# A change to a kernel

A Trainium2 kernel in Tile for eight cores. Each change is traced through the code before it is run; then its result is given, and at the end why.

## The inputs

From the reference program:

~~~python
kernel_name = 'mk_xattn_seq_d1_seqx_r4_9772ff'
~~~

The reference program's inputs, by name, type and shape, before any split over the cores:

~~~text
x: bfloat16 [16, 256, 256]
ctx_768: bfloat16 [16, 256, 192]
L0_xattn_ln1_g: bfloat16 [256]
L0_xattn_ln1_b: bfloat16 [256]
L0_xattn_ln2_g: bfloat16 [256]
L0_xattn_ln2_b: bfloat16 [256]
L0_xattn_ln3_g: bfloat16 [256]
L0_xattn_ln3_b: bfloat16 [256]
L0_xattn_sa_wq: bfloat16 [256, 1024]
L0_xattn_sa_wk: bfloat16 [256, 1024]
L0_xattn_sa_wv: bfloat16 [256, 1024]
L0_xattn_sa_wo: bfloat16 [1024, 256]
L0_xattn_sa_bo: bfloat16 [256]
L0_xattn_ca_wq: bfloat16 [256, 1024]
L0_xattn_ca_wk: bfloat16 [192, 1024]
L0_xattn_ca_wv: bfloat16 [192, 1024]
L0_xattn_ca_wo: bfloat16 [1024, 256]
L0_xattn_ca_bo: bfloat16 [256]
L0_xattn_ff_w1: bfloat16 [256, 2048]
L0_xattn_ff_b1: bfloat16 [2048]
L0_xattn_ff_w2: bfloat16 [1024, 256]
L0_xattn_ff_b2: bfloat16 [256]
~~~

## The kernel

This version passes the check below.

~~~python
from concourse import mybir
import concourse.bass as bass
from concourse.masks import make_identity
BF = mybir.dt.bfloat16
F32 = mybir.dt.float32
ALU = mybir.AluOpType
ACT = mybir.ActivationFunctionType
CORES = ("core_a", "core_b", "hbm")
P = 128
NB = 2
H = 16
EPS = 1e-5
def input_shard_spec():
    return {"x": (CORES, None, None), "ctx_768": (CORES, None, None)}
def kernel(tc, ins, outs):
    nc = tc.nc
    out = outs[0]
    g = lambda n: ins["L0_xattn_" + n]
    with (
        tc.sbuf_pool(name="const", bufs=1) as cst,
        tc.sbuf_pool(name="work", bufs=2) as wk,
        tc.psum_pool(name="psS", bufs=2) as psS,
        tc.psum_pool(name="psO", bufs=2) as psO,
        tc.psum_pool(name="psP", bufs=2) as psP,
    ):
        x = ins["x"]
        xt = []
        for b in range(NB):
            t = cst.tile([P, 2, 256], BF, name=f"x{b}")
            nc.sync.dma_start(out=t[:], in_=x[b].rearrange("(p j) d -> p j d", j=2))
            xt.append(t)
        vecs = cst.tile([28, 128], BF, name="vecs")
        r = 0
        for n in ("ln1_g", "ln1_b", "ln2_g", "ln2_b", "ln3_g", "ln3_b"):
            nc.scalar.dma_start(out=vecs[r : r + 2, :], in_=g(n)[:].rearrange("(c p) -> c p", p=128))
            r += 2
        nc.scalar.dma_start(out=vecs[12:28, :], in_=g("ff_b1")[:].rearrange("(c p) -> c p", p=128))
        def loadw(name, k, c, n):
            t = cst.tile([k, c, n], BF, name=name)
            nc.sync.dma_start(out=t[:], in_=g(name)[:, :].rearrange("(c k) n -> k c n", k=k))
            return t
        sa_wq = loadw("sa_wq", 128, 2, 1024)
        sa_wk = loadw("sa_wk", 128, 2, 1024)
        sa_wv = loadw("sa_wv", 128, 2, 1024)
        ct = []
        for b in range(NB):
            t = cst.tile([P, 2, 192], BF, name=f"c{b}")
            nc.sync.dma_start(out=t[:], in_=ins["ctx_768"][b].rearrange("(p j) d -> p j d", j=2))
            ct.append(t)
        ca_wk = loadw("ca_wk", 96, 2, 1024)
        ca_wv = loadw("ca_wv", 96, 2, 1024)
        sa_wo = loadw("sa_wo", 128, 8, 256)
        ca_wq = loadw("ca_wq", 128, 2, 1024)
        ca_wo = loadw("ca_wo", 128, 8, 256)
        ff_w1 = loadw("ff_w1", 128, 2, 2048)
        ff_w2 = loadw("ff_w2", 128, 8, 256)
        bias = {}
        for n in ("sa_bo", "ca_bo", "ff_b2"):
            t = cst.tile([P, 256], BF, name=n)
            nc.gpsimd.dma_start(out=t[:], in_=g(n)[:].unsqueeze(0).broadcast_to([P, 256]))
            bias[n] = t
        ident = cst.tile([P, P], BF, name="ident")
        make_identity(nc, ident[:])
        mhalf = cst.tile([P, 2], F32, name="mhalf")
        nc.gpsimd.memset(mhalf[:], -0.5)
        pv = psP.tile([P, 28], BF, name="pv", tag="pp")
        nc.tensor.transpose(pv[:], vecs[:], ident[:28, :28])
        vc = cst.tile([P, 28], F32, name="vc")
        nc.vector.tensor_copy(vc[:], pv[:])
        lng = lambda i, c: vc[:, 4 * i + c : 4 * i + c + 1]
        lnb = lambda i, c: vc[:, 4 * i + 2 + c : 4 * i + 3 + c]
        def layernorm_T(i, xin):
            st = wk.tile([P, 2, 6], F32, name="st")
            mv = wk.tile([P, 2, 2], F32, name="mv")
            for j in range(2):
                nc.vector.bn_stats(st[:, j, :], xin[:, j, :])
                nc.vector.bn_aggr(mv[:, j, :], st[:, j, :])
            ve = wk.tile([P, 2], F32, name="ve")
            nc.gpsimd.tensor_scalar(ve[:], mv[:, :, 1], EPS, None, ALU.add)
            rs = wk.tile([P, 2], F32, name="rs")
            nc.gpsimd.tensor_tensor(rs[:], ve[:], mhalf[:], ALU.pow)
            z = wk.tile([P, 2, 256], BF, name="z")
            pt = psP.tile([P, 2, 256], BF, name="pt", tag="pp")
            for j in range(2):
                nc.vector.tensor_scalar(z[:, j, :], xin[:, j, :], mv[:, j, 0:1], rs[:, j : j + 1], ALU.subtract, ALU.mult)
                for c in range(2):
                    nc.tensor.transpose(pt[:, c, j * 128 : (j + 1) * 128], z[:, j, c * 128 : (c + 1) * 128], ident[:])
            hT = wk.tile([P, 2, 256], BF, name="hT")
            for c in range(2):
                nc.vector.tensor_scalar(hT[:, c, :], pt[:, c, :], lng(i, c), lnb(i, c), ALU.mult, ALU.add)
            return hT
        evi = [0]
        def evac(o, i):
            evi[0] += 1
            if evi[0] % 3 == 0:
                nc.scalar.copy(o, i)
            else:
                nc.vector.tensor_copy(o, i)
        def projT(w, hT, name):
            o = wk.tile([P, 8, 256], BF, name=name)
            for m2 in range(4):
                ps = psP.tile([P, 2, 256], F32, name="ps", tag="pp")
                for mm in range(2):
                    m = m2 * 2 + mm
                    for c in range(2):
                        nc.tensor.matmul(ps[:, mm, :], w[:, c, m * 128 : (m + 1) * 128], hT[:, c, :], start=c == 0, stop=c == 1)
                evac(o[:, m2 * 2 : m2 * 2 + 2, :], ps[:])
            return o
        def projV(w, hT, name):
            o = wk.tile([P, 2, H, 65], BF, name=name)
            nc.gpsimd.memset(o[:, :, :, 64:65], 1.0)
            for kt in range(2):
                for hf in range(2):
                    ps = psP.tile([P, 8, 64], F32, name="ps", tag="pp")
                    for c in range(2):
                        nc.tensor.matmul(ps[:], hT[:, c, kt * 128 : (kt + 1) * 128], w[:, c, hf * 512 : (hf + 1) * 512], start=c == 0, stop=c == 1)
                    evac(o[:, kt, hf * 8 : (hf + 1) * 8, 0:64], ps[:])
            return o
        def attention(qT, kT, v):
            oT = wk.tile([P, 8, 256], BF, name="oT")
            for hp in range(8):
                s = psS.tile([P, 2, 2, 256], F32, name="s")
                for kt in range(2):
                    for j in range(2):
                        r = slice(64 * j, 64 * j + 64)
                        nc.tensor.matmul(s[:, j, kt, :], kT[r, hp, kt * 128 : (kt + 1) * 128], qT[r, hp, :], start=True, stop=True)
                p = wk.tile([P, 2, 2, 256], BF, name="p", bufs=3)
                nc.scalar.activation(p[:], s[:], ACT.Exp, scale=0.125)
                o = psO.tile([P, 2, 2, 65], F32, name="o")
                for qt in range(2):
                    for j in range(2):
                        for kt in range(2):
                            nc.tensor.matmul(o[:, qt, j, :], p[:, j, kt, qt * 128 : (qt + 1) * 128], v[:, kt, 2 * hp + j, :], start=kt == 0, stop=kt == 1)
                rec = wk.tile([P, 2, 2, 1], F32, name="rec")
                nc.vector.reciprocal(rec[:], o[:, :, :, 64:65])
                on = wk.tile([P, 2, 2, 64], BF, name="on", bufs=3)
                nc.vector.tensor_tensor(on[:], o[:, :, :, 0:64], rec[:].broadcast_to([P, 2, 2, 64]), ALU.mult)
                pt = psP.tile([P, 2, 128], BF, name="pt2", tag="pp")
                for qt in range(2):
                    nc.tensor.transpose(pt[:, qt, :], on[:, qt].rearrange("p a b -> p (a b)"), ident[:])
                nc.vector.tensor_copy(oT[:, hp, :], pt[:].rearrange("p a b -> p (a b)"))
            return oT
        def outproj(oT, w, res, name):
            ps = psP.tile([P, 2, 256], F32, name="ps", tag="pp")
            for qt in range(2):
                for c in range(8):
                    nc.tensor.matmul(ps[:, qt, :], oT[:, c, qt * 128 : (qt + 1) * 128], w[:, c, :], start=c == 0, stop=c == 7)
            o = wk.tile([P, 2, 256], F32, name=name)
            nc.vector.tensor_tensor(o[:], ps[:], res[:], ALU.add)
            return o
        def addbias(xin, b, name):
            o = wk.tile([P, 2, 256], F32, name=name)
            nc.gpsimd.tensor_tensor(o[:], xin[:], b[:].unsqueeze(1).broadcast_to([P, 2, 256]), ALU.add)
            return o
        def transpose_ctx(b):
            cT = wk.tile([96, 2, 256], BF, name="cT")
            pt = psP.tile([96, 2, 256], BF, name="pt", tag="pp")
            for j in range(2):
                for c in range(2):
                    nc.tensor.transpose(pt[:, c, j * 128 : (j + 1) * 128], ct[b][:, j, c * 96 : (c + 1) * 96], ident[:])
            nc.vector.tensor_copy(cT[:], pt[:])
            return cT
        fin = cst.tile([P, 4, 256], BF, name="fin")
        hT = [layernorm_T(0, xt[b]) for b in range(NB)]
        xb = [addbias(xt[b], bias["sa_bo"], "xb") for b in range(NB)]
        q = [None] * 2
        k = [None] * 2
        v = [None] * 2
        k2 = [None] * 2
        v2 = [None] * 2
        x1 = [None] * 2
        for b in range(NB):
            q[b] = projT(sa_wq, hT[b], "q")
            k[b] = projT(sa_wk, hT[b], "k")
            v[b] = projV(sa_wv, hT[b], "v")
        for b in range(NB):
            oT = attention(q[b], k[b], v[b])
            cT = transpose_ctx(b)
            k2[b] = projT(ca_wk, cT, "k2")
            v2[b] = projV(ca_wv, cT, "v2")
            x1[b] = outproj(oT, sa_wo, xb[b], "x1")
        for b in range(NB):
            h2 = layernorm_T(1, x1[b])
            xb1 = addbias(x1[b], bias["ca_bo"], "xb")
            q2 = projT(ca_wq, h2, "q")
            oT = attention(q2, k2[b], v2[b])
            x2 = outproj(oT, ca_wo, xb1, "x2")
            h3 = layernorm_T(2, x2)
            xb2 = addbias(x2, bias["ff_b2"], "xb")
            u = wk.tile([P, 8, 256], BF, name="u")
            for m in range(8):
                ps = psP.tile([P, 2, 256], F32, name="ps", tag="pp")
                for t in range(2):
                    mm = m + 8 * t
                    for c in range(2):
                        nc.tensor.matmul(ps[:, t, :], ff_w1[:, c, mm * 128 : (mm + 1) * 128], h3[:, c, :], start=c == 0, stop=c == 1)
                ge = wk.tile([P, 256], BF, name="ge")
                nc.scalar.activation(ge[:], ps[:, 1, :], ACT.Gelu, bias=vc[:, 20 + m : 21 + m])
                nc.vector.scalar_tensor_tensor(u[:, m, :], ps[:, 0, :], vc[:, 12 + m : 13 + m], ge[:], ALU.add, ALU.mult)
            ps = psP.tile([P, 2, 256], F32, name="ps", tag="pp")
            for qt in range(2):
                for c in range(8):
                    nc.tensor.matmul(ps[:, qt, :], u[:, c, qt * 128 : (qt + 1) * 128], ff_w2[:, c, :], start=c == 0, stop=c == 7)
            nc.vector.tensor_tensor(fin[:, 2 * b : 2 * b + 2, :], ps[:], xb2[:], ALU.add)
        every = cst.tile([P, 8, 1024], BF, name="every")
        with tc.collective(replica_groups=[list(range(8))], shared_outs=[every[:]], sems=1) as cc:
            (recv,) = cc.sems
            inc = cc.remote_dma_broadcast_einops(every[:], fin[:].rearrange("p a b -> p (a b)"), remote_sem=recv, repeat="R p f -> S p R f")
            cc.wait_inc(recv, inc, acquire=[every[:]])
        for b in range(NB):
            nc.sync.dma_start(
                out=out[:, :, :].rearrange("(r b) (p j) d -> b p r (j d)", b=2, j=2)[b],
                in_=every[:, :, b * 512 : (b + 1) * 512],
            )
~~~

## The check

Each version is built for the chip and then run in the instruction-level simulator with its race detector on. The run must end, and the outputs must be finite and agree with the reference within bounds. A version can fail by a data race, a semaphore race, a deadlock, NaN or inf, wrong values, a read of memory that it has not written, or a refusal by the build. The simulator fills memory that was never written with NaN and refuses most reads of bytes that still belong to an earlier tile. Tile gives a tile its slot at its first write; tiles of one tag take their slots in the order in which the code first writes them, while other ready work may be reordered; a deadlock over slots is found when the kernel is built.

## Change 1, to the kernel above

~~~diff
--- before.py
+++ after.py
@@ -10,205 +10,325 @@
 NB = 2
 H = 16
 EPS = 1e-5
+NWARM = 10
 def input_shard_spec():
     return {"x": (CORES, None, None), "ctx_768": (CORES, None, None)}
 def kernel(tc, ins, outs):
     nc = tc.nc
-    out = outs[0]
-    g = lambda n: ins["L0_xattn_" + n]
     with (
         tc.sbuf_pool(name="const", bufs=1) as cst,
         tc.sbuf_pool(name="work", bufs=2) as wk,
         tc.psum_pool(name="psS", bufs=2) as psS,
-        tc.psum_pool(name="psO", bufs=2) as psO,
+        tc.psum_pool(name="psO", bufs=1) as psO,
         tc.psum_pool(name="psP", bufs=2) as psP,
+        tc.manual_schedule(engines={mybir.EngineType.PE}),
     ):
-        x = ins["x"]
-        xt = []
+        emit(tc, nc, ins, outs[0], cst, wk, psS, psO, psP)
+def emit(tc, nc, ins, out, cst, wk, psS, psO, psP):
+    g = lambda n: ins["L0_xattn_" + n]
+    x = ins["x"]
+    vec1 = cst.tile([4, 128], BF, name="vec1")
+    vec2 = cst.tile([24, 128], BF, name="vec2")
+    def loadv(t, r, n, k):
+        nc.scalar.dma_start(out=t[r : r + k, :], in_=g(n)[:].rearrange("(c p) -> c p", p=128))
+    xt = [cst.tile([P, 2, 256], BF, name=f"x{b}") for b in range(NB)]
+    ct = [cst.tile([P, 2, 192], BF, name=f"c{b}") for b in range(NB)]
+    def loadx(b):
+        nc.sync.dma_start(out=xt[b][:], in_=x[b].rearrange("(p j) d -> p j d", j=2))
+    def loadc(b):
+        nc.sync.dma_start(out=ct[b][:], in_=ins["ctx_768"][b].rearrange("(p j) d -> p j d", j=2))
+    def loadw(name, k, c, n):
+        t = cst.tile([k, c, n], BF, name=name)
+        nc.sync.dma_start(out=t[:], in_=g(name)[:, :].rearrange("(c k) n -> k c n", k=k))
+        return t
+    loadx(0)
+    loadv(vec1, 0, "ln1_g", 2)
+    loadv(vec1, 2, "ln1_b", 2)
+    sa_wq = loadw("sa_wq", 128, 2, 1024)
+    sa_wk = loadw("sa_wk", 128, 2, 1024)
+    sa_wv = loadw("sa_wv", 128, 2, 1024)
+    loadx(1)
+    for i, n in enumerate(("ln2_g", "ln2_b", "ln3_g", "ln3_b")):
+        loadv(vec2, 2 * i, n, 2)
+    loadv(vec2, 8, "ff_b1", 16)
+    sa_wo = loadw("sa_wo", 128, 8, 256)
+    loadc(0)
+    loadc(1)
+    ca_wk = loadw("ca_wk", 96, 2, 1024)
+    ca_wv = loadw("ca_wv", 96, 2, 1024)
+    ca_wq = loadw("ca_wq", 128, 2, 1024)
+    ca_wo = loadw("ca_wo", 128, 8, 256)
+    ff_w1 = loadw("ff_w1", 128, 2, 2048)
+    ff_w2 = loadw("ff_w2", 128, 8, 256)
+    ident = cst.tile([P, P], BF, name="ident")
+    make_identity(nc, ident[:])
+    mhalf = cst.tile([P, 2], F32, name="mhalf")
+    nc.gpsimd.memset(mhalf[:], -0.5)
+    bias = {}
+    for n in ("sa_bo", "ca_bo", "ff_b2"):
+        t = cst.tile([P, 256], BF, name=n)
+        nc.gpsimd.dma_start(out=t[:], in_=g(n)[:].unsqueeze(0).broadcast_to([P, 256]))
+        bias[n] = t
+    warm = cst.tile([P, 512], BF, name="warm")
+    nc.vector.memset(warm[:], 0.0)
+    for _ in range(NWARM):
+        pw = psP.tile([P, 512], F32, name="pw", tag="pp")
+        nc.tensor.matmul(pw[:], warm[:, :128], warm[:], start=True, stop=True)
+    def vec_cols(t, n, name):
+        pv = psP.tile([P, n], BF, name="pv", tag="pp")
+        nc.tensor.transpose(pv[:], t[:], ident[:n, :n])
+        c = cst.tile([P, n], F32, name=name)
+        nc.vector.tensor_copy(c[:], pv[:])
+        return c
+    vcs = {}
+    def lngb(i, c):
+        t, o = (vcs[1], 0) if i == 0 else (vcs[2], 4 * (i - 1))
+        return t[:, o + c : o + c + 1], t[:, o + 2 + c : o + 3 + c]
+    def ln_stats(i, b, xin):
+        st = wk.tile([P, 2, 6], F32, name="st")
+        mv = wk.tile([P, 2, 2], F32, name="mv")
+        ve = wk.tile([P, 2], F32, name="ve")
+        rs = wk.tile([P, 2], F32, name="rs")
+        z = wk.tile([P, 2, 256], BF, name="z")
+        for j in range(2):
+            nc.vector.bn_stats(st[:, j, :], xin[:, j, :])
+            nc.vector.bn_aggr(mv[:, j, :], st[:, j, :])
+        nc.gpsimd.tensor_scalar(ve[:], mv[:, :, 1], EPS, None, ALU.add)
+        nc.gpsimd.tensor_tensor(rs[:], ve[:], mhalf[:], ALU.pow)
+        for j in range(2):
+            nc.vector.tensor_scalar(z[:, j, :], xin[:, j, :], mv[:, j, 0:1], rs[:, j : j + 1], ALU.subtract, ALU.mult)
+        return z
+    def ln_T(i, b, z):
+        pt = psP.tile([P, 2, 256], BF, name="pt", tag="pp")
+        for j in range(2):
+            for c in range(2):
+                nc.tensor.transpose(pt[:, c, j * 128 : (j + 1) * 128], z[:, j, c * 128 : (c + 1) * 128], ident[:])
+        hT = cst.tile([P, 2, 256], BF, name=f"hT{i}{b}")
+        for c in range(2):
+            gc, bc = lngb(i, c)
+            nc.vector.tensor_scalar(hT[:, c, :], pt[:, c, :], gc, bc, ALU.mult, ALU.add)
+        return hT
+    evi = [0]
+    def evac(o, i):
+        evi[0] += 1
+        if evi[0] % 5 in (0, 2):
+            nc.vector.tensor_copy(o, i)
+        else:
+            nc.scalar.copy(o, i)
+    def unitT(w, hT, o, m2):
+        ps = psP.tile([P, 2, 256], F32, name="ps", tag="pp")
+        for mm in range(2):
+            m = m2 * 2 + mm
+            for c in range(2):
+                nc.tensor.matmul(ps[:, mm, :], w[:, c, m * 128 : (m + 1) * 128], hT[:, c, :], start=c == 0, stop=c == 1)
+        evac(o[:, m2 * 2 : m2 * 2 + 2, :], ps[:])
+    def unitV(w, hT, o, kt, hf):
+        ps = psP.tile([P, 8, 64], F32, name="ps", tag="pp")
+        for c in range(2):
+            nc.tensor.matmul(ps[:], hT[:, c, kt * 128 : (kt + 1) * 128], w[:, c, hf * 512 : (hf + 1) * 512], start=c == 0, stop=c == 1)
+        evac(o[:, kt, hf * 8 : (hf + 1) * 8, 0:64], ps[:])
+    def newv(name):
+        o = cst.tile([P, 2, H, 65], BF, name=name)
+        nc.gpsimd.memset(o[:, :, :, 64:65], 1.0)
+        return o
+    newq = lambda name: cst.tile([P, 8, 256], BF, name=name)
+    T = {}
+    for a in "sc":
         for b in range(NB):
-            t = cst.tile([P, 2, 256], BF, name=f"x{b}")
-            nc.sync.dma_start(out=t[:], in_=x[b].rearrange("(p j) d -> p j d", j=2))
-            xt.append(t)
-        vecs = cst.tile([28, 128], BF, name="vecs")
-        r = 0
-        for n in ("ln1_g", "ln1_b", "ln2_g", "ln2_b", "ln3_g", "ln3_b"):
-            nc.scalar.dma_start(out=vecs[r : r + 2, :], in_=g(n)[:].rearrange("(c p) -> c p", p=128))
-            r += 2
-        nc.scalar.dma_start(out=vecs[12:28, :], in_=g("ff_b1")[:].rearrange("(c p) -> c p", p=128))
-        def loadw(name, k, c, n):
-            t = cst.tile([k, c, n], BF, name=name)
-            nc.sync.dma_start(out=t[:], in_=g(name)[:, :].rearrange("(c k) n -> k c n", k=k))
-            return t
-        sa_wq = loadw("sa_wq", 128, 2, 1024)
-        sa_wk = loadw("sa_wk", 128, 2, 1024)
-        sa_wv = loadw("sa_wv", 128, 2, 1024)
-        ct = []
-        for b in range(NB):
-            t = cst.tile([P, 2, 192], BF, name=f"c{b}")
-            nc.sync.dma_start(out=t[:], in_=ins["ctx_768"][b].rearrange("(p j) d -> p j d", j=2))
-            ct.append(t)
-        ca_wk = loadw("ca_wk", 96, 2, 1024)
-        ca_wv = loadw("ca_wv", 96, 2, 1024)
-        sa_wo = loadw("sa_wo", 128, 8, 256)
-        ca_wq = loadw("ca_wq", 128, 2, 1024)
-        ca_wo = loadw("ca_wo", 128, 8, 256)
-        ff_w1 = loadw("ff_w1", 128, 2, 2048)
-        ff_w2 = loadw("ff_w2", 128, 8, 256)
-        bias = {}
-        for n in ("sa_bo", "ca_bo", "ff_b2"):
-            t = cst.tile([P, 256], BF, name=n)
-            nc.gpsimd.dma_start(out=t[:], in_=g(n)[:].unsqueeze(0).broadcast_to([P, 256]))
-            bias[n] = t
-        ident = cst.tile([P, P], BF, name="ident")
-        make_identity(nc, ident[:])
-        mhalf = cst.tile([P, 2], F32, name="mhalf")
-        nc.gpsimd.memset(mhalf[:], -0.5)
-        pv = psP.tile([P, 28], BF, name="pv", tag="pp")
-        nc.tensor.transpose(pv[:], vecs[:], ident[:28, :28])
-        vc = cst.tile([P, 28], F32, name="vc")
-        nc.vector.tensor_copy(vc[:], pv[:])
-        lng = lambda i, c: vc[:, 4 * i + c : 4 * i + c + 1]
-        lnb = lambda i, c: vc[:, 4 * i + 2 + c : 4 * i + 3 + c]
-        def layernorm_T(i, xin):
-            st = wk.tile([P, 2, 6], F32, name="st")
-            mv = wk.tile([P, 2, 2], F32, name="mv")
-            for j in range(2):
-                nc.vector.bn_stats(st[:, j, :], xin[:, j, :])
-                nc.vector.bn_aggr(mv[:, j, :], st[:, j, :])
-            ve = wk.tile([P, 2], F32, name="ve")
-            nc.gpsimd.tensor_scalar(ve[:], mv[:, :, 1], EPS, None, ALU.add)
-            rs = wk.tile([P, 2], F32, name="rs")
-            nc.gpsimd.tensor_tensor(rs[:], ve[:], mhalf[:], ALU.pow)
-            z = wk.tile([P, 2, 256], BF, name="z")
-            pt = psP.tile([P, 2, 256], BF, name="pt", tag="pp")
-            for j in range(2):
-                nc.vector.tensor_scalar(z[:, j, :], xin[:, j, :], mv[:, j, 0:1], rs[:, j : j + 1], ALU.subtract, ALU.mult)
-                for c in range(2):
-                    nc.tensor.transpose(pt[:, c, j * 128 : (j + 1) * 128], z[:, j, c * 128 : (c + 1) * 128], ident[:])
-            hT = wk.tile([P, 2, 256], BF, name="hT")
+            T["q", a, b] = newq(f"q{a}{b}")
+            T["k", a, b] = newq(f"k{a}{b}")
+            T["v", a, b] = newv(f"v{a}{b}")
+            T["oT", a, b] = newq(f"oT{a}{b}")
+    hT = {}
+    cT = {}
+    W = {("q", "s"): sa_wq, ("k", "s"): sa_wk, ("v", "s"): sa_wv, ("q", "c"): ca_wq, ("k", "c"): ca_wk, ("v", "c"): ca_wv}
+    def src(t, a, b):
+        if a == "s":
+            return hT[0, b]
+        return hT[1, b] if t == "q" else cT[b]
+    def QK(t, a, b, u):
+        return lambda: unitT(W[t, a], src(t, a, b), T[t, a, b], u)
+    def V(a, b, kt, hf):
+        return lambda: unitV(W["v", a], src("v", a, b), T["v", a, b], kt, hf)
+    def tr_ctx(b):
+        t = cst.tile([96, 2, 256], BF, name=f"cT{b}")
+        pt = psP.tile([96, 2, 256], BF, name="pt", tag="pp")
+        for j in range(2):
             for c in range(2):
-                nc.vector.tensor_scalar(hT[:, c, :], pt[:, c, :], lng(i, c), lnb(i, c), ALU.mult, ALU.add)
-            return hT
-        evi = [0]
-        def evac(o, i):
-            evi[0] += 1
-            if evi[0] % 3 == 0:
-                nc.scalar.copy(o, i)
-            else:
-                nc.vector.tensor_copy(o, i)
-        def projT(w, hT, name):
-            o = wk.tile([P, 8, 256], BF, name=name)
-            for m2 in range(4):
-                ps = psP.tile([P, 2, 256], F32, name="ps", tag="pp")
-                for mm in range(2):
-                    m = m2 * 2 + mm
-                    for c in range(2):
-                        nc.tensor.matmul(ps[:, mm, :], w[:, c, m * 128 : (m + 1) * 128], hT[:, c, :], start=c == 0, stop=c == 1)
-                evac(o[:, m2 * 2 : m2 * 2 + 2, :], ps[:])
-            return o
-        def projV(w, hT, name):
-            o = wk.tile([P, 2, H, 65], BF, name=name)
-            nc.gpsimd.memset(o[:, :, :, 64:65], 1.0)
+                nc.tensor.transpose(pt[:, c, j * 128 : (j + 1) * 128], ct[b][:, j, c * 96 : (c + 1) * 96], ident[:])
+        evac(t[:], pt[:])
+        cT[b] = t
+    def addbias(xin, b, name):
+        o = cst.tile([P, 2, 256], F32, name=name)
+        nc.gpsimd.tensor_tensor(o[:], xin[:], b[:].unsqueeze(1).broadcast_to([P, 2, 256]), ALU.add)
+        return o
+    res = {}
+    zt = {}
+    def outproj_half(a, b, qt):
+        w = sa_wo if a == "s" else ca_wo
+        if qt == 0:
+            T["x", a, b] = cst.tile([P, 2, 256], F32, name=f"x{a}{b}")
+        o = T["x", a, b]
+        ps = psP.tile([P, 256], F32, name="ps", tag="pp")
+        for c in range(8):
+            nc.tensor.matmul(ps[:], T["oT", a, b][:, c, qt * 128 : (qt + 1) * 128], w[:, c, :], start=c == 0, stop=c == 7)
+        nc.vector.tensor_tensor(o[:, qt, :], ps[:], res[a, b][:, qt, :], ALU.add)
+        if qt == 1:
+            i = 1 if a == "s" else 2
+            zt[i, b] = ln_stats(i, b, o)
+            res["c" if a == "s" else "f", b] = addbias(o, bias["ca_bo" if a == "s" else "ff_b2"], f"res{a}{b}")
+    def OP(a, b, qt):
+        return lambda: outproj_half(a, b, qt)
+    def LNT(i, b):
+        def f():
+            hT[i, b] = ln_T(i, b, zt[i, b])
+        return f
+    groups = [(a, b, gi) for a in "sc" for b in range(NB) for gi in range(4)]
+    ptiles = {}
+    otile = {}
+    def S(n):
+        a, b, gi = groups[n]
+        qT, kT = T["q", a, b], T["k", a, b]
+        ss = []
+        for i in range(2):
+            hp = 2 * gi + i
+            s = psS.tile([P, 2, 2, 256], F32, name="s")
             for kt in range(2):
-                for hf in range(2):
-                    ps = psP.tile([P, 8, 64], F32, name="ps", tag="pp")
-                    for c in range(2):
-                        nc.tensor.matmul(ps[:], hT[:, c, kt * 128 : (kt + 1) * 128], w[:, c, hf * 512 : (hf + 1) * 512], start=c == 0, stop=c == 1)
-                    evac(o[:, kt, hf * 8 : (hf + 1) * 8, 0:64], ps[:])
-            return o
-        def attention(qT, kT, v):
-            oT = wk.tile([P, 8, 256], BF, name="oT")
-            for hp in range(8):
-                s = psS.tile([P, 2, 2, 256], F32, name="s")
-                for kt in range(2):
-                    for j in range(2):
-                        r = slice(64 * j, 64 * j + 64)
-                        nc.tensor.matmul(s[:, j, kt, :], kT[r, hp, kt * 128 : (kt + 1) * 128], qT[r, hp, :], start=True, stop=True)
-                p = wk.tile([P, 2, 2, 256], BF, name="p", bufs=3)
-                nc.scalar.activation(p[:], s[:], ACT.Exp, scale=0.125)
-                o = psO.tile([P, 2, 2, 65], F32, name="o")
-                for qt in range(2):
-                    for j in range(2):
-                        for kt in range(2):
-                            nc.tensor.matmul(o[:, qt, j, :], p[:, j, kt, qt * 128 : (qt + 1) * 128], v[:, kt, 2 * hp + j, :], start=kt == 0, stop=kt == 1)
-                rec = wk.tile([P, 2, 2, 1], F32, name="rec")
-                nc.vector.reciprocal(rec[:], o[:, :, :, 64:65])
-                on = wk.tile([P, 2, 2, 64], BF, name="on", bufs=3)
-                nc.vector.tensor_tensor(on[:], o[:, :, :, 0:64], rec[:].broadcast_to([P, 2, 2, 64]), ALU.mult)
-                pt = psP.tile([P, 2, 128], BF, name="pt2", tag="pp")
-                for qt in range(2):
-                    nc.tensor.transpose(pt[:, qt, :], on[:, qt].rearrange("p a b -> p (a b)"), ident[:])
-                nc.vector.tensor_copy(oT[:, hp, :], pt[:].rearrange("p a b -> p (a b)"))
-            return oT
-        def outproj(oT, w, res, name):
-            ps = psP.tile([P, 2, 256], F32, name="ps", tag="pp")
+                for j in range(2):
+                    r = slice(64 * j, 64 * j + 64)
+                    nc.tensor.matmul(s[:, j, kt, :], kT[r, hp, kt * 128 : (kt + 1) * 128], qT[r, hp, :], start=True, stop=True)
+            ss.append(s)
+        for i in range(2):
+            p = wk.tile([P, 2, 2, 256], BF, name="p", bufs=4)
+            nc.scalar.activation(p[:], ss[i][:], ACT.Exp, scale=0.125)
+            ptiles[n, i] = p
+    def AV(n):
+        a, b, gi = groups[n]
+        v = T["v", a, b]
+        o = psO.tile([P, 2, 512], F32, name="o")
+        otile[n] = o
+        for i in range(2):
+            p = ptiles[n, i]
+            hp = 2 * gi + i
+            ov = o[:, i, 0:260].rearrange("p (a b c) -> p a b c", a=2, b=2)
             for qt in range(2):
-                for c in range(8):
-                    nc.tensor.matmul(ps[:, qt, :], oT[:, c, qt * 128 : (qt + 1) * 128], w[:, c, :], start=c == 0, stop=c == 7)
-            o = wk.tile([P, 2, 256], F32, name=name)
-            nc.vector.tensor_tensor(o[:], ps[:], res[:], ALU.add)
-            return o
-        def addbias(xin, b, name):
-            o = wk.tile([P, 2, 256], F32, name=name)
-            nc.gpsimd.tensor_tensor(o[:], xin[:], b[:].unsqueeze(1).broadcast_to([P, 2, 256]), ALU.add)
-            return o
-        def transpose_ctx(b):
-            cT = wk.tile([96, 2, 256], BF, name="cT")
-            pt = psP.tile([96, 2, 256], BF, name="pt", tag="pp")
-            for j in range(2):
-                for c in range(2):
-                    nc.tensor.transpose(pt[:, c, j * 128 : (j + 1) * 128], ct[b][:, j, c * 96 : (c + 1) * 96], ident[:])
-            nc.vector.tensor_copy(cT[:], pt[:])
-            return cT
-        fin = cst.tile([P, 4, 256], BF, name="fin")
-        hT = [layernorm_T(0, xt[b]) for b in range(NB)]
-        xb = [addbias(xt[b], bias["sa_bo"], "xb") for b in range(NB)]
-        q = [None] * 2
-        k = [None] * 2
-        v = [None] * 2
-        k2 = [None] * 2
-        v2 = [None] * 2
-        x1 = [None] * 2
-        for b in range(NB):
-            q[b] = projT(sa_wq, hT[b], "q")
-            k[b] = projT(sa_wk, hT[b], "k")
-            v[b] = projV(sa_wv, hT[b], "v")
-        for b in range(NB):
-            oT = attention(q[b], k[b], v[b])
-            cT = transpose_ctx(b)
-            k2[b] = projT(ca_wk, cT, "k2")
-            v2[b] = projV(ca_wv, cT, "v2")
-            x1[b] = outproj(oT, sa_wo, xb[b], "x1")
-        for b in range(NB):
-            h2 = layernorm_T(1, x1[b])
-            xb1 = addbias(x1[b], bias["ca_bo"], "xb")
-            q2 = projT(ca_wq, h2, "q")
-            oT = attention(q2, k2[b], v2[b])
-            x2 = outproj(oT, ca_wo, xb1, "x2")
-            h3 = layernorm_T(2, x2)
-            xb2 = addbias(x2, bias["ff_b2"], "xb")
-            u = wk.tile([P, 8, 256], BF, name="u")
-            for m in range(8):
-                ps = psP.tile([P, 2, 256], F32, name="ps", tag="pp")
-                for t in range(2):
+                for j in range(2):
+                    for kt in range(2):
+                        nc.tensor.matmul(ov[:, qt, j, :], p[:, j, kt, qt * 128 : (qt + 1) * 128], v[:, kt, 2 * hp + j, :], start=kt == 0, stop=kt == 1)
+        ov = o[:, :, 0:260].rearrange("p i (a c) -> p i a c", a=4)
+        rec = recs[:, n]
+        nc.vector.reciprocal(rec[:], ov[:, :, :, 64:65])
+        on = wk.tile([P, 2, 4, 64], BF, name="on", bufs=3)
+        nc.vector.tensor_tensor(on[:], ov[:, :, :, 0:64], rec[:].broadcast_to([P, 2, 4, 64]), ALU.mult)
+        ptiles[n] = on
+    def TR(n):
+        a, b, gi = groups[n]
+        on = ptiles[n]
+        pt = psP.tile([P, 2, 2, 128], BF, name="pt2", tag="pp")
+        for i in range(2):
+            for qt in range(2):
+                nc.tensor.transpose(pt[:, i, qt, :], on[:, i, 2 * qt : 2 * qt + 2, :].rearrange("p a b -> p (a b)"), ident[:])
+        nc.vector.tensor_copy(T["oT", a, b][:, 2 * gi : 2 * gi + 2, :], pt[:].rearrange("p i a b -> p i (a b)"))
+    recs = cst.tile([P, 16, 2, 4, 1], F32, name="recs")
+    fin = [[cst.tile([P, 256], BF, name=f"fin{b}{qt}") for qt in range(2)] for b in range(NB)]
+    u = [cst.tile([P, 8, 256], BF, name=f"u{b}") for b in range(NB)]
+    def FF1(b, m2):
+        def f():
+            s = psS.tile([P, 2, 2, 256], F32, name="s")
+            h3 = hT[2, b]
+            for i in range(2):
+                m = 2 * m2 + i
+                for t in (1, 0):
                     mm = m + 8 * t
                     for c in range(2):
-                        nc.tensor.matmul(ps[:, t, :], ff_w1[:, c, mm * 128 : (mm + 1) * 128], h3[:, c, :], start=c == 0, stop=c == 1)
-                ge = wk.tile([P, 256], BF, name="ge")
-                nc.scalar.activation(ge[:], ps[:, 1, :], ACT.Gelu, bias=vc[:, 20 + m : 21 + m])
-                nc.vector.scalar_tensor_tensor(u[:, m, :], ps[:, 0, :], vc[:, 12 + m : 13 + m], ge[:], ALU.add, ALU.mult)
-            ps = psP.tile([P, 2, 256], F32, name="ps", tag="pp")
+                        nc.tensor.matmul(s[:, i, t, :], ff_w1[:, c, mm * 128 : (mm + 1) * 128], h3[:, c, :], start=c == 0, stop=c == 1)
+            for i in range(2):
+                m = 2 * m2 + i
+                ge = wk.tile([P, 256], BF, name="ge", bufs=4)
+                nc.scalar.activation(ge[:], s[:, i, 1, :], ACT.Gelu, bias=vcs[2][:, 16 + m : 17 + m])
+                nc.vector.scalar_tensor_tensor(u[b][:, m, :], s[:, i, 0, :], vcs[2][:, 8 + m : 9 + m], ge[:], ALU.add, ALU.mult)
+        return f
+    def FF2(b, qt):
+        def f():
+            ps = psP.tile([P, 256], F32, name="ps", tag="pp")
+            for c in range(8):
+                nc.tensor.matmul(ps[:], u[b][:, c, qt * 128 : (qt + 1) * 128], ff_w2[:, c, :], start=c == 0, stop=c == 7)
+            nc.vector.tensor_tensor(fin[b][qt][:], ps[:], res["f", b][:, qt, :], ALU.add)
+        return f
+    zt[0, 0] = ln_stats(0, 0, xt[0])
+    vcs[1] = vec_cols(vec1, 4, "vc1")
+    hT[0, 0] = ln_T(0, 0, zt[0, 0])
+    zt[0, 1] = ln_stats(0, 1, xt[1])
+    for b in range(NB):
+        res["s", b] = addbias(xt[b], bias["sa_bo"], f"xb{b}")
+    def VEC2():
+        vcs[2] = vec_cols(vec2, 24, "vc2")
+    CTX = lambda b: (lambda: tr_ctx(b))
+    s0 = [QK("q", "s", 0, 0), QK("k", "s", 0, 0)]
+    plan = {
+        0: [QK("q", "s", 0, 1), QK("k", "s", 0, 1), V("s", 0, 0, 0), V("s", 0, 1, 0)],
+        1: [QK("q", "s", 0, 2), QK("k", "s", 0, 2), V("s", 0, 0, 1), V("s", 0, 1, 1), LNT(0, 1)],
+        2: [QK("q", "s", 0, 3), QK("k", "s", 0, 3), QK("q", "s", 1, 0), QK("k", "s", 1, 0)],
+        3: [QK("q", "s", 1, 1), QK("k", "s", 1, 1), V("s", 1, 0, 0), V("s", 1, 1, 0)],
+        4: [QK("q", "s", 1, 2), V("s", 1, 0, 1), QK("k", "s", 1, 2), VEC2, V("s", 1, 1, 1), OP("s", 0, 0), OP("s", 0, 1)],
+        5: [QK("q", "s", 1, 3), QK("k", "s", 1, 3), CTX(0), QK("k", "c", 0, 0), V("c", 0, 0, 0)],
+        6: [CTX(1), V("c", 0, 1, 0), LNT(1, 0), QK("k", "c", 0, 1), QK("q", "c", 0, 0)],
+        7: [QK("q", "c", 0, 1), V("c", 0, 0, 1), V("c", 0, 1, 1), QK("k", "c", 0, 2)],
+        8: [QK("q", "c", 0, 2), QK("k", "c", 0, 3), QK("q", "c", 0, 3), OP("s", 1, 0), OP("s", 1, 1)],
+        9: [QK("k", "c", 1, 0), V("c", 1, 0, 0), V("c", 1, 1, 0)],
+        10: [QK("k", "c", 1, 1), LNT(1, 1), QK("q", "c", 1, 0)],
+        11: [QK("q", "c", 1, 1), QK("k", "c", 1, 2), V("c", 1, 0, 1)],
+        12: [V("c", 1, 1, 1), QK("q", "c", 1, 2), OP("c", 0, 0), OP("c", 0, 1)],
+        13: [QK("k", "c", 1, 3), QK("q", "c", 1, 3)],
+        14: [LNT(2, 0)],
+        15: [],
+    }
+    for f in s0:
+        f()
+    for n in range(16):
+        S(n)
+        fl = list(plan[n])
+        if n == 0:
+            for f in fl:
+                f()
+            continue
+        k1 = max(0, min(1, len(fl) - 2))
+        for f in fl[:k1]:
+            f()
+        AV(n - 1)
+        for f in fl[k1 : k1 + 2]:
+            f()
+        TR(n - 1)
+        for f in fl[k1 + 2 :]:
+            f()
+    groups8 = [list(range(8))]
+    every = [[cst.tile([P, 8, 256], BF, name=f"ev{b}{qt}") for qt in range(2)] for b in range(NB)]
+    with tc.collective(replica_groups=groups8, shared_outs=[every[b][qt][:] for b in range(NB) for qt in range(2)], sems=4) as cc:
+        incs = {}
+        def send(b, qt):
+            e = every[b][qt]
+            incs[b, qt] = cc.remote_dma_broadcast_einops(e[:], fin[b][qt][:], remote_sem=cc.sems[2 * b + qt], repeat="R p f -> S p R f")
+        FF1(0, 0)()
+        AV(15)
+        FF1(0, 1)()
+        TR(15)
+        outproj_half("c", 1, 0)
+        outproj_half("c", 1, 1)
+        FF1(0, 2)()
+        FF1(0, 3)()
+        FF2(0, 0)()
+        send(0, 0)
+        FF2(0, 1)()
+        send(0, 1)
+        LNT(2, 1)()
+        for m in range(4):
+            FF1(1, m)()
+        FF2(1, 0)()
+        send(1, 0)
+        FF2(1, 1)()
+        send(1, 1)
+        ov = out[:, :, :].rearrange("(r b) (p j) d -> b j p r d", b=2, j=2)
+        for b in range(NB):
             for qt in range(2):
-                for c in range(8):
-                    nc.tensor.matmul(ps[:, qt, :], u[:, c, qt * 128 : (qt + 1) * 128], ff_w2[:, c, :], start=c == 0, stop=c == 7)
-            nc.vector.tensor_tensor(fin[:, 2 * b : 2 * b + 2, :], ps[:], xb2[:], ALU.add)
-        every = cst.tile([P, 8, 1024], BF, name="every")
-        with tc.collective(replica_groups=[list(range(8))], shared_outs=[every[:]], sems=1) as cc:
-            (recv,) = cc.sems
-            inc = cc.remote_dma_broadcast_einops(every[:], fin[:].rearrange("p a b -> p (a b)"), remote_sem=recv, repeat="R p f -> S p R f")
-            cc.wait_inc(recv, inc, acquire=[every[:]])
-        for b in range(NB):
-            nc.sync.dma_start(
-                out=out[:, :, :].rearrange("(r b) (p j) d -> b p r (j d)", b=2, j=2)[b],
-                in_=every[:, :, b * 512 : (b + 1) * 512],
-            )
+                cc.wait_inc(cc.sems[2 * b + qt], incs[b, qt], acquire=[every[b][qt][:]])
+                nc.sync.dma_start(out=ov[b, qt], in_=every[b][qt][:])
~~~

### Trace

1. The hunk:
   - Pools: `psO` goes to `bufs=1`, and `tc.manual_schedule(engines={mybir.EngineType.PE})` is added, so TensorE keeps program order.
   - Loads: `vecs` is split into `vec1` [4,128] and `vec2` [24,128], and the DMAs are reordered.
   - `warm`: a memset and ten matmuls into tag `pp`.
   - `ln_stats` and `ln_T` are split. `hT`, `cT`, q, k, v, `oT` and the residuals become single `cst` tiles.
   - `outproj_half` works on one `qt`. Attention is cut into `S`, `AV` and `TR` over 16 groups of two head pairs.
   - `plan` lists filler work per group, and the driver loop slices it with `k1`.
   - `FF1` uses tag `s`. `FF2`, four `fin` tiles, four `every` tiles, four semaphores and four output DMAs follow.

2. PSUM space. An `s` tile holds 2·2·256 fp32 values, which is 4096 bytes or two banks; two slots take four. The `o` tile [P,2,512] fp32 takes two banks in one slot. Tag `pp` has at most 512 fp32, so two slots take two. The total is 8 banks, exactly what the Trainium skill's PSUM page gives. In `ov`, each `i` starts at column 512·i and uses 260 columns, so every matmul stays inside one bank.

3. Accumulation groups. Could a later `start` clear a group still open in the same bank? In `AV`, the `kt` loop is innermost, so each group of two finishes before the next starts. `FF1` and `unitT` also finish their `c` loop before moving on. No two groups are open together, and the suspicion closes.

4. Constants. `lngb(1, c)` gives `vcs[2]` columns 0+c and 2+c, and `lngb(2, c)` gives 4+c and 6+c. `ff_b1` fills rows 8 to 23, so value biases are 8+m and gate biases are 16+m. These match the load rows. `VEC2` runs in `plan[4]`, ahead of `LNT(1, 0)` in `plan[6]`.

5. Producers of `S(n)`. Unit u covers head pairs 2u and 2u+1, which is group `gi=u`. `S(0)` follows `s0`. `S(4)` needs q and k of (s,1) unit 0, issued in `plan[2]`. `S(8)` needs k(c,0,0) from `plan[5]` and q(c,0,0) from `plan[6]`. `S(11)` needs unit 3, both in `plan[8]`. `S(15)` needs unit 3 of (c,1), both in `plan[13]`. Every one is written earlier.

6. Producers of `AV`. `AV(0)` at n=1 needs V(s,0,·,0) from `plan[0]`. `AV(2)` at n=3 needs half 1 from `plan[1]`. `AV(8)` at n=9 needs V(c,0,·,0), from `plan[5]` and `plan[6]`. `AV(14)` at n=15 needs V(c,1,·,1), from `plan[11]` and `plan[12]`. The ones columns come from `newv`. All are written earlier.

7. Slots of `p`, `on` and `o`. `S(n)` writes two `p` tiles; with four slots these reuse group n-2, whose `AV` ran in iteration n-1. `o` has one slot, and `AV(n)` waits only for VectorE's reciprocal and multiply on group n-1, whose inputs are already issued. No cycle is visible.

8. Which fills run before `TR(n-1)`? The loop runs `fl[:k1]`, then `AV(n - 1)`, then `fl[k1 : k1 + 2]`, then `TR(n - 1)`, then the remainder. With four or more entries k1 = 1, so three fills precede `TR`. `outproj_half` reads `T["oT", a, b][:, c, ...]` for c from 0 to 7, so it needs all four `TR` calls of its batch.
   - n=4: seven entries. The first three are two QK and one V. `TR(3)` follows, then `VEC2`, V and both `OP("s", 0, ·)`. The order is right.
   - n=8: five entries. The first three are QK. `TR(7)` follows, then `OP("s", 1, 0)` and `OP("s", 1, 1)`. The order is right.
   - n=12: `[V("c", 1, 1, 1), QK("q", "c", 1, 2), OP("c", 0, 0), OP("c", 0, 1)]`, four entries, with k1 = min(1, 2) = 1. `fl[:1]` is V. `AV(11)` runs. `fl[1:3]` is QK and `OP("c", 0, 0)`. Only then comes `TR(11)`, and `OP("c", 0, 1)` is last.

9. Does anything else write those columns of `oT` first? Group 11 is (c, 0, gi=3). `TR(11)` alone copies into `T["oT", "c", 0][:, 6:8, :]`, while `TR(8)` to `TR(10)` fill chunks 0 to 5. The tile comes from `cst` through `newq("oTc0")`, with no memset. `OP("c", 0, 0)` runs matmuls for c=6 and c=7 with `T["oT", a, b][:, c, 0:128]` as stationary operand. Those bytes have no prior writer in program order. Tile can only make `TR(11)` wait for this read; it cannot bring the write forward. TensorE order is fixed by `manual_schedule`, so no schedule repairs it.

10. What follows from the read? The matmul at c=6 takes bytes never written, which the simulator fills with NaN. Undetected, these would pass through `ps` into `T["x", "c", 0]`, `ln_stats` and the output. The first event is the unwritten read itself.

11. The rest, briefly. `OP("c", 0, 1)` comes after `TR(11)`. `LNT(2, 0)` at n=14 follows the statistics from n=12. In the tail, `TR(15)` precedes both `outproj_half("c", 1, ·)`. `hT[2, 0]` exists before `FF1(0, 0)`. Each `every` tile has its own semaphore and its own `wait_inc` before its output DMA, so increments of different sends do not mix.

12. Weighing. The banks, groups, slots and semaphores close. The certain fault is at n=12, where `OP("c", 0, 0)` runs ahead of `TR(11)` and reads two chunks of `oTc0` that nobody has written. It occurs on every schedule and core. The forecast is a read of never-written memory; NaN being reported is the nearest alternative description.

Verdict before the run: it reads memory that it has not written, or goes out of bounds (chance of passing: 3 in 100).

### Result

The version deadlocked.

~~~text
concourse.bass_interp.DeadlockException: Deadlock detected!
Tile vc1_225 (needed by I-226, InstTensorCopy from kernel.py::81) is waiting for a slot of tag 'vc1' (without tag= or offset=, a tile's tag is its name) of pool 'const' (bufs=1); all of that tag's slots are held by vc1_200.
If the tiles on a line above must be live at the same time, raise bufs= for their tag or give some of them another tag.
Core 0, ins I-233, InstTensorScalarPtr from kernel.py::109 deadlocked waiting for instruction I-226, InstTensorCopy from kernel.py::81 to complete in instruction I-233
Core 0, ins I-234, InstTensorScalarPtr from kernel.py::109 deadlocked waiting for instruction I-226, InstTensorCopy from kernel.py::81 to complete in instruction I-234
Core 0, ins I-234, InstTensorScalarPtr from kernel.py::109 deadlocked waiting for instruction I-233, InstTensorScalarPtr from kernel.py::109 to start in instruction I-234
Core 0, ins I-253, InstMatmult from kernel.py::123 deadlocked waiting for instruction I-233, InstTensorScalarPtr from kernel.py::109 to complete in instruction I-253
Core 0, ins I-254, InstMatmult from kernel.py::123 deadlocked waiting for instruction I-234, InstTensorScalarPtr from kernel.py::109 to complete in instruction I-254
Core 0, ins I-254, InstMatmult from kernel.py::123 deadlocked waiting for instruction I-253, InstMatmult from kernel.py::123 to start in instruction I-254
Core 0, ins I-255, InstMatmult from kernel.py::123 deadlocked waiting for instruction I-254, InstMatmult from kernel.py::123 to start in instruction I-255
Core 0, ins I-256, InstMatmult from kernel.py::123 deadlocked waiting
~~~

## Trying a fix

The message says vc1_225, needed by the InstTensorCopy I-226, waits for the single slot of tag 'vc1' in pool 'const', held by vc1_200. With a = "c" and b = 1, T["v", a, b] = newv(f"v{a}{b}") names a value tile "vc1" and memsets it first. vec_cols(vec1, 4, "vc1") then uses the same name. Its copy waits for a value tile read only by AV(12) to AV(15), behind q and k matmuls that need hT and hence this copy. A separate name for the columns is enough; "vc2" meets no other tile. Steps 8 and 9 also found OP("c", 0, 0) ahead of TR(11). A third fill before it in plan[12] cures that: QK("k", "c", 1, 3), taken from plan[13].

~~~diff
--- before.py
+++ after.py
@@ -257,5 +257,5 @@
         return f
     zt[0, 0] = ln_stats(0, 0, xt[0])
-    vcs[1] = vec_cols(vec1, 4, "vc1")
+    vcs[1] = vec_cols(vec1, 4, "vcol1")
     hT[0, 0] = ln_T(0, 0, zt[0, 0])
     zt[0, 1] = ln_stats(0, 1, xt[1])
@@ -279,6 +279,6 @@
         10: [QK("k", "c", 1, 1), LNT(1, 1), QK("q", "c", 1, 0)],
         11: [QK("q", "c", 1, 1), QK("k", "c", 1, 2), V("c", 1, 0, 1)],
-        12: [V("c", 1, 1, 1), QK("q", "c", 1, 2), OP("c", 0, 0), OP("c", 0, 1)],
-        13: [QK("k", "c", 1, 3), QK("q", "c", 1, 3)],
+        12: [V("c", 1, 1, 1), QK("q", "c", 1, 2), QK("k", "c", 1, 3), OP("c", 0, 0), OP("c", 0, 1)],
+        13: [QK("q", "c", 1, 3)],
         14: [LNT(2, 0)],
         15: [],
~~~

The two tiles get separate tags, so the copy no longer waits for AV(15). With five entries at n=12, three fills precede TR(11) and both OP calls follow it. S(15) still finds both unit 3 tiles, and n=13 keeps one fill. The extra tag costs 16 bytes of data per partition before padding, against a rough total near 192 KiB. The remaining risk is a fault in the collective tail that the deadlock hid; passing is likely. Chance of passing: 85 in 100.

The patched version passed the check.

The run confirms that the patched version builds and passes, though it was not run on a chip. The patch cures the slot deadlock. The moved `QK("k", "c", 1, 3)` gives up its place as a fill of n=13 and puts `OP("c", 0, 0)` behind `TR(11)`, an order that its read of `oT` needs. No run tested the `plan` hunk alone, so its need is read from the code. The forecast's total "near 192 KiB" recounts to about 185 KiB.

## Why change 1 failed

Without `tag=`, a tile's tag is its name, and in `cst` with `bufs=1` a second tile of that name waits until the first has had its last use. Before the change the value tiles came from `wk` under the names `v` and `v2`, and the only column tile was `vc` in `cst`. The data alone closes the cycle: `AV(12)` to `AV(15)` read `p` tiles computed from q of (c, 1), which descends through `hT[1, 1]` and the self-attention output from `hT[0, 1]`, and that needs the blocked copy. Letting TensorE reorder its work would therefore not release the slot.

On a chip. The build stops while the instructions are being ordered, so no program exists and nothing reaches a chip.

The trace in hindsight. Step 7 found "No cycle is visible" after looking only at the slots of `p`, `on` and `o`, and step 12 repeated that the slots close. No step compared the names of the `cst` tiles. Step 4 checked the columns of `vcs`, the load rows and the place of `VEC2`, but not whether `"vc1"` named only one tile. Expanding `f"v{a}{b}"` gives vs0, vs1, vc0 and vc1, and the last equals the string passed to `vec_cols`.

Steps 8 and 9 read the second fault correctly, but that read was not run, because the build stopped first. So step 10's "The first event is the unwritten read itself" and step 12's "It occurs on every schedule and core" are false: the first event is the deadlock over the slot.

To carry over. When a change moves many tiles into a `bufs=1` pool with names built from f-strings, write out every expanded name and compare it with every other name in that pool. Without `tag=`, `offset=` or a `bufs=` of their own, two tiles of one name there share one slot, and the second waits until the first is released. That deadlocks where the last use of the first depends on the second.
